# A change to a kernel

A Trainium2 kernel in raw Bass. Each change is traced through the code before it is run; then its result is given, and at the end why.

## The inputs

From the reference program:

~~~python
kernel_name = 'mk_conv_attn_hybrid_d2_conv_nchw384_r4_2e5aeb'
~~~

The reference program's inputs, by name, type and shape:

~~~text
x: float32 [32, 96, 32, 32]
L0_conv_qkv_w: float32 [96, 288]
L0_conv_proj_w: float32 [96, 96]
L0_conv_proj_b: float32 [96]
L0_conv_ln_g: float32 [96]
L0_conv_ln_b: float32 [96]
L0_conv_fc1_w: float32 [96, 384]
L0_conv_fc1_b: float32 [384]
L0_conv_fc2_w: float32 [384, 96]
L0_conv_fc2_b: float32 [96]
L1_attn_Wk: float32 [96, 96]
L1_attn_Wq: float32 [96, 96]
L1_attn_Wv: float32 [96, 96]
L1_attn_Wp: float32 [96, 96]
L1_attn_bp: float32 [96]
L1_ffn_W1: float32 [384, 96]
L1_ffn_b1: float32 [384]
L1_ffn_W2: float32 [96, 384]
L1_ffn_b2: float32 [96]
~~~

## The kernel

This version passes the check below. Parts that the changes do not touch are left out, as marked.

~~~python
import concourse.bass as bass
from concourse import mybir
from contextlib import ExitStack
import math
FP32 = mybir.dt.float32
BF16 = mybir.dt.bfloat16
U32 = mybir.dt.uint32
ALU = mybir.AluOpType
ACT = mybir.ActivationFunctionType
AX = mybir.AxisListType
BATCH, C, SIDE = 32, 96, 32
L = SIDE * SIDE
P = 128
TILES = L // P
BANK = 512
# ... lines 16 to 19 left out
HEADS, HD = 6, C // 6
ROWS = L * C // HD
NHEADS = BATCH * HEADS
PW = 3 * HD // 2
PACK = PW + HD + PW
STACK = 6 * HD
# ... lines 26 to 28 left out
NEG = -1.0e30
def _bcast(ap, axis, n):
    ap = ap.unsqueeze(axis)
    shape = list(ap.shape)
    shape[axis] = n
    return ap.broadcast_to(shape)
def _above(sem_wait, sem, value):
    if not isinstance(value, int) or value > 0:
        sem_wait(sem, value)
def _constants(nc, ctx):
    def sb(name, shape, dt=FP32):
        return ctx.enter_context(nc.sbuf_tensor(name, shape, dt))
    w = {}
    w["ident"] = sb("ident", [P, P])
    w["ident_bf"] = sb("ident_bf", [P, P], BF16)
    w["mask_queries"] = sb("mask_queries", [P, P], BF16)
# ... lines 45 to 62 left out
def prepare(nc, w, A):
    ctx = ExitStack()
    with ctx:
        def sb(name, shape, dt=FP32):
            return ctx.enter_context(nc.sbuf_tensor(name, shape, dt))
        def sem(name):
            return ctx.enter_context(nc.semaphore(name))
# ... lines 70 to 95 left out
        bank = [ctx.enter_context(nc.psum_tensor(f"prep{i}", [P, BANK], FP32)) for i in range(8)]
# ... lines 97 to 121 left out
        with nc.Block() as block:
# ... lines 123 to 129 left out
            def _(pool):
# ... lines 131 to 134 left out
                link(pool.affine_select(out=w["ident"][:, :], in_=w["ident"][:, :], compare_op=ALU.not_equal,
                                        fill=1.0, base=0, pattern=[[-1, P]], channel_multiplier=1), 2)
                link(pool.memset(w["ident_bf"][:, :], 0.0), 3)
                link(pool.affine_select(out=w["ident_bf"][:, :], in_=w["ident_bf"][:, :], compare_op=ALU.not_equal,
                                        fill=1.0, base=0, pattern=[[-1, P]], channel_multiplier=1), 4)
                link(pool.memset(w["mask_queries"][:, :], 0.0), 5)
                link(pool.affine_select(out=w["mask_queries"][:, :], in_=w["mask_queries"][:, :],
                                        compare_op=ALU.is_ge, fill=NEG, base=0, pattern=[[-1, P]],
                                        channel_multiplier=1), 6)
                n = 6
                for name, size, value in (("group_mean", GN_CH, 1.0 / GN_CH),
# ... lines 146 to 148 left out
                    link(pool.affine_select(out=v, in_=v, compare_op=ALU.is_ge, fill=0.0, base=0,
                                            pattern=[[-size, C // size], [0, size]], channel_multiplier=1), n + 2)
                    link(pool.affine_select(out=v, in_=v, compare_op=ALU.is_ge, fill=0.0, base=size - 1,
                                            pattern=[[size, C // size], [0, size]], channel_multiplier=-1), n + 3)
                    n += 3
                link(pool.memset(w["centre"][:, :], -1.0 / C), n + 1)
                link(pool.affine_select(out=w["centre"][:, :], in_=w["centre"][:, :], compare_op=ALU.not_equal,
                                        fill=1.0 - 1.0 / C, base=0, pattern=[[-1, C]], channel_multiplier=1), n + 2)
# ... lines 157 to 205 left out
            def _(pe):
# ... lines 207 to 218 left out
                for k in range(CHUNKS):
                    mm = pe.transpose(bank[7][:, k * C:(k + 1) * C], w2_raw[:, k * P:(k + 1) * P], idn[0:C, 0:C])
# ... lines 221 to 227 left out
def _pipeline(eng, body, items, stages, unroll, ahead=0):
    first = -(-(stages + 2) // unroll) * unroll
    count = (items - ahead - first) // unroll
    last = first + count * unroll
    def peeled(i):
        body(i, i % unroll, i // unroll, lambda s: 0 <= i - s < items)
    for i in range(-ahead, first):
        peeled(i)
    with eng.Fori(0, count) as k:
        for r in range(unroll):
            body(k * unroll + (first + r), r, k + first // unroll, lambda s: True)
    for i in range(last, items + stages - 1):
        peeled(i)
def _dmas(lap, slot, back, slots):
    return (lap + ((slot - back) // slots + 1)) * 16
def conv_block(nc, w, x_in, x1, rows):
    with ExitStack() as ctx:
        def sb(name, shape, dt=FP32):
            return ctx.enter_context(nc.sbuf_tensor("cb_" + name, shape, dt))
        def sem(name):
            return ctx.enter_context(nc.semaphore("cb_" + name))
        X = sb("x", [C, 2, L])
        XR = sb("x_again", [C, 2, L])
        X1 = sb("x1", [C, 2, L])
        XS = sb("xs", [C, 2, L])
# ... lines 253 to 256 left out
        QKV = sb("qkv", [P, 2, TILES, 4 * C])
# ... lines 258 to 264 left out
        KH = sb("k_hat", [P, 2, TILES, C])
        XN = sb("xn", [P, 2, TILES, C])
# ... lines 267 to 272 left out
        OH = sb("o_hat", [P, TILES, C])
        AM = sb("attn_matrix", [C, C])
        MM = sb("query_matrix", [C, C])
        XNT = sb("xn_t", [C, L])
        OHT = sb("o_hat_t", [C, L])
# ... lines 278 to 288 left out
        pq, pt, pf, po = (ctx.enter_context(nc.psum_tensor("cb_ps_" + n, [P, 2 * BANK], FP32))
                          for n in ("qkv", "turn", "hidden", "out"))
        KV, M_, G_ = po[0:C, 0:C], po[0:C, C:2 * C], po[0:C, 2 * C:2 * C + 3]
# ... lines 292 to 300 left out
        S = {n: sem(n) for n in names}
        def halves(ps):
            return ps[:, :].rearrange("p (a n) -> p a n", a=2)[:, :, 0:4 * C]
        with nc.Block() as block:
            @block.sync
            def _(sp):
                def body(i, r, lap, on):
# ... lines 308 to 326 left out
            def _(dve):
                def body(i, r, lap, on):
# ... lines 329 to 365 left out
                    if on(1):
                        dve.wait_ge(S["squares"], 2 * i)
                        dve.tensor_reduce(VS[:, :], SQ[:, :, 2 * C:3 * C], AX.X, ALU.add)
                        dve.tensor_reduce(NS[:, :, :],
                                          SQ[:, :, 0:2 * C].rearrange("p t (h d) -> p t h d", d=LIN_DIM),
                                          AX.X, ALU.add).then_inc(S["norm_sums"], 1)
# ... lines 372 to 375 left out
                        dve.tensor_tensor(XN[:, q, :, :], QKV[:, q, :, 3 * C:4 * C], _bcast(XRS[:, :], 2, C),
                                          ALU.mult).then_inc(S["xn_ready"], 1)
                        dve.tensor_tensor(KH[:, q, :, :].rearrange("p t (h d) -> p t h d", d=LIN_DIM),
                                          QKV[:, q, :, C:2 * C].rearrange("p t (h d) -> p t h d", d=LIN_DIM),
                                          _bcast(KR[:, :, :], 3, LIN_DIM), ALU.mult).then_inc(S["khat_ready"], 1)
                    if on(-1):
                        dve.wait_ge(x_loaded[q], _dmas(lap, r, -1, 2))
                        for a in range(2):
                            dve.bn_stats(STATS[:, a, :], X[:, q, a * BANK:(a + 1) * BANK]).then_inc(S["bn_parts"], 1)
                        dve.wait_ge(S["bn_parts"], 2 * i + 4)
                        _above(dve.wait_ge, S["g_done"], i + 1)
                    if on(3):
                        dve.wait_ge(S["out_done"], i - 2)
                        dve.wait_ge(xr_loaded[q], _dmas(lap, r, 3, 2))
                        _above(dve.wait_ge, x1_stored[q], _dmas(lap, r, 5, 2))
                        _above(dve.wait_ge, S["a_psum"], TILES * (i - 4))
                        dve.scalar_tensor_tensor(out=X1[:, q, :], in0=po[0:C, :], scalar=w["out_bias"][:, 0:1],
                                                 in1=XR[:, q, :], op0=ALU.add, op1=ALU.add).then_inc(S["x1_ready"], 1)
                    if on(-1):
                        dve.bn_aggr(MV[:, 0:2], STATS[:, :, :]).then_inc(S["bn_done"], 1)
                        dve.wait_ge(S["bn_done"], i + 2)
                        dve.scalar_tensor_tensor(out=MV[:, 2:3], in0=MV[:, 0:1], scalar=MV[:, 0:1], in1=MV[:, 1:2],
                                                 op0=ALU.mult, op1=ALU.add).then_inc(S["mv_ready"], 1)
                    if on(2):
                        dve.wait_ge(S["u_done"], i - 1)
                        dve.wait_ge(S["qv_ready"], i - 1)
                        _above(dve.wait_ge, S["ohat_ready"], i - 2)
# ... lines 403 to 406 left out
                    if on(0):
# ... lines 408 to 410 left out
                        _above(dve.wait_ge, S["u_done"], i - 1)
                        dve.tensor_scalar(XS[:, r, :], X[:, r, :], GS[:, 0:1], GV[:, 2:3], ALU.subtract,
                                          ALU.mult).then_inc(S["xs_ready"], 1)
                _pipeline(dve, body, BATCH, 7, 2, ahead=1)
            @block.gpsimd
            def _(pool):
                def body(i, r, lap, on):
                    q = (r + 1) % 2
                    if on(3):
                        pool.wait_ge(S["o_scale"], i - 2)
                        _above(pool.wait_ge, S["oht_psum"], i - 3)
                        pool.tensor_tensor(OH[:, :, :].rearrange("p t (h d) -> p (t h) d", d=LIN_DIM),
                                           O[:, :, :].rearrange("p t (h d) -> p (t h) d", d=LIN_DIM),
                                           _bcast(OI[:, :], 2, LIN_DIM), ALU.mult).then_inc(S["ohat_ready"], 1)
                    if on(5):
                        pool.wait_ge(S["a_scale"], i - 4)
                        _above(pool.wait_ge, rows_stored[q], _dmas(lap, r, 7, 2))
                        v = PK[:, q, :, PW:PW + HD].bitcast(FP32).rearrange("p (t j) d -> p t j d", j=HEADS)
                        pool.tensor_tensor(v, AQKV[:, q, :, 2 * C:3 * C].rearrange("p t (j d) -> p t j d", d=HD),
                                           _bcast(_bcast(ASC[:, q, :], 2, HEADS), 3, HD),
                                           ALU.mult).then_inc(S["v_ready"], 1)
                        pool.wait_ge(S["high_ready"], i - 4)
                        _above(pool.wait_ge, S["low_ready"], i - 5)
                        pool.tensor_tensor(AR1[:, :, :, :], AQK[:, :, :, :], part(q, 0),
                                           ALU.subtract).then_inc(S["rest_ready"], 1)
                    if on(1):
                        pool.wait_ge(S["norm_roots"], 2 * i)
                        pool.tensor_tensor(QV[:, q, :, :].rearrange("p t (h d) -> p t h d", d=LIN_DIM),
                                           QKV[:, q, :, 2 * C:3 * C].rearrange("p t (h d) -> p t h d", d=LIN_DIM),
                                           _bcast(NR[:, q, :, 0:8], 3, LIN_DIM), ALU.mult).then_inc(S["qv_ready"], 1)
                    if on(5):
                        pool.tensor_tensor(part(q, 1), AQK[:, :, :, :], part(q, 0),
                                           ALU.subtract).then_inc(S["mid_ready"], 1)
                _pipeline(pool, body, BATCH, 7, 2)
            @block.scalar
            def _(act):
                def body(i, r, lap, on):
# ... lines 448 to 451 left out
                    if on(2):
                        act.wait_ge(S["xnt_psum"], i - 1)
                        act.activation(XNT[:, :], pt[0:C, :], ACT.Copy).then_inc(S["xnt_ready"], 1)
# ... lines 455 to 461 left out
                    if on(1):
                        for t in range(TILES):
                            act.wait_ge(S["qkv_psum"], 8 * (i - 1) + t + 1)
                            act.activation(QKV[:, q, t, :], pq[:, (t % 2) * BANK:(t % 2) * BANK + 4 * C],
                                           ACT.Copy).then_inc(S["qkv_copied"], 1)
# ... lines 467 to 470 left out
                    if on(3):
                        act.wait_ge(S["oht_psum"], i - 2)
                        act.activation(OHT[:, :], pt[0:C, :], ACT.Copy).then_inc(S["oht_ready"], 1)
                    if on(5):
                        act.wait_ge(S["qk_ready"], i - 4)
                        _above(act.wait_ge, rows_stored[q], _dmas(lap, r, 7, 2))
                        act.activation(part(q, 0), AQK[:, :, :, :], ACT.Copy).then_inc(S["high_ready"], 1)
# ... lines 478 to 486 left out
                    if on(2):
                        for k in range(CHUNKS):
                            for a in range(2):
                                act.wait_ge(S["fc1_psum"], 6 * (i - 2) + 2 * k + a + 1)
                                act.activation(HT[:, r, k, a * BANK:(a + 1) * BANK], pf[:, a * BANK:(a + 1) * BANK],
                                               ACT.Silu, bias=w["fc1_bias"][:, k:k + 1]).then_inc(S["hid_ready"], 1)
                    if on(4):
                        for t in range(TILES):
                            act.wait_ge(S["a_psum"], TILES * (i - 4) + t + 1)
                            if t == 0:
                                _above(act.wait_ge, S["v_ready"], i - 5)
                                _above(act.wait_ge, S["a_sums"], i - 4)
                            act.activation(AQKV[:, r, t, :], pq[:, (t % 2) * BANK:(t % 2) * BANK + 3 * C], ACT.Copy)
                            act.activation(ASQ[:, t, :], pq[:, (t % 2) * BANK + 3 * C:(t % 2) * BANK + 4 * C],
                                           ACT.Square).then_inc(S["a_copied"], 1)
                _pipeline(act, body, BATCH, 7, 2)
            @block.tensor
            def _(pe):
                def hidden(i, k):
                    for a in range(2):
                        if k:
                            pe.wait_ge(S["hid_ready"], 6 * (i - 2) + 2 * k + a - 1)
                        pe.matmul(pf[:, a * BANK:(a + 1) * BANK], w["fc1"][:, k * P:(k + 1) * P],
                                  XNT[:, a * BANK:(a + 1) * BANK], start=True, stop=True).then_inc(S["fc1_psum"], 1)
                def body(i, r, lap, on):
                    q = (r + 1) % 2
                    if on(2):
                        pe.wait_ge(S["xn_ready"], i - 1)
                        _above(pe.wait_ge, S["oht_ready"], i - 3)
                        for t in range(TILES):
                            mm = pe.transpose(pt[0:C, t * P:(t + 1) * P], XN[:, r, t, :], w["ident"][:, :])
                        mm.then_inc(S["xnt_psum"], 1)
# ... lines 519 to 521 left out
                    if on(2):
                        for t in range(TILES):
                            mm = pe.matmul(KV, KH[:, r, t, :], QKV[:, r, t, 2 * C:3 * C], start=(t == 0),
                                           stop=(t == TILES - 1))
                        mm.then_inc(S["kv_done"], 1)
# ... lines 527 to 530 left out
                    if on(1):
                        pe.wait_ge(S["xs_ready"], i)
                        for t in range(TILES):
# ... lines 534 to 539 left out
                            pe.matmul(pq[:, (t % 2) * BANK:(t % 2) * BANK + 4 * C], XS[:, q, t * P:(t + 1) * P],
# ... lines 541 to 545 left out
                    if on(3):
# ... lines 547 to 549 left out
                        for t in range(TILES):
                            mm = pe.transpose(pt[0:C, t * P:(t + 1) * P], OH[:, t, :], w["ident"][:, :])
                        mm.then_inc(S["oht_psum"], 1)
                    if on(2):
                        pe.wait_ge(S["xnt_ready"], i - 1)
                        _above(pe.wait_ge, S["o_ready"], i - 2)
                        hidden(i, 0)
                    if on(3):
                        if on(2):
                            pe.wait_ge(S["m_ready"], i - 1)
                        for a in range(2):
                            half = slice(a * BANK, (a + 1) * BANK)
                            for k in range(CHUNKS):
                                pe.matmul(po[0:C, half], w["fc2"][:, k, :], HT[:, q, k, half], start=(k == 0),
                                          stop=False)
                            if a == 0:
                                pe.wait_ge(S["oht_ready"], i - 2)
                            mm = pe.matmul(po[0:C, half], w["proj"][:, :], OHT[:, half], start=False, stop=True)
                        mm.then_inc(S["out_done"], 1)
                    if on(2):
                        hidden(i, 1)
                        hidden(i, 2)
                    if on(4):
                        for t in range(TILES):
                            if t >= 2:
                                pe.wait_ge(S["a_copied"], 8 * (i - 4) + t - 1)
                            elif on(1):
                                pe.wait_ge(S["qkv_copied"], 8 * (i - 1) + t + 7)
                            elif on(5):
                                pe.wait_ge(S["a_copied"], 8 * (i - 5) + t + 7)
                            pe.matmul(pq[:, (t % 2) * BANK:(t % 2) * BANK + 4 * C], X1[:, r, t * P:(t + 1) * P],
                                      w["w_attn"][:, :], start=True, stop=True).then_inc(S["a_psum"], 1)
                    if on(2):
                        pe.wait_ge(S["m_ready"], i - 1)
                        pe.wait_ge(S["hid_ready"], 6 * (i - 1))
                        for t in range(TILES):
                            c0 = (t // 4) * BANK + (t % 4) * C
                            mm = pe.matmul(pf[:, c0:c0 + C], XS[:, r, t * P:(t + 1) * P], MM[:, :], start=True,
                                           stop=True)
                        mm.then_inc(S["u_done"], 1)
                _pipeline(pe, body, BATCH, 7, 2)
def _score_units():
    half = TILES // 2
    units = [[(kb, kb, 1) for kb in range(half)], [(kb, kb, 1) for kb in range(half, TILES)]]
    units += [[(kb, half, half)] for kb in range(half)]
    units += [[(kb, kb + 1, half - 1 - kb), (TILES - 2 - kb, TILES - 1 - kb, kb + 1)] for kb in range(half - 1)]
    return units
def _quarter(qb):
    half = TILES // 2
    return qb if qb < half else TILES - 1 - qb
def causal_attention(nc, w, rows, att):
# ... lines 601 to 620 stand in the diff
        def pb(name, shape, dt=FP32):
            return ctx.enter_context(nc.psum_tensor("at_ps_" + name, shape, dt))
        def sem(name):
            return ctx.enter_context(nc.semaphore("at_" + name))
        ST = sb("stacks", [P, SLOTS, TILES, PACK], U32)
        SPREAD = sb("spread", [P, SLOTS, 2, TILES, P], BF16)
        TURNED = sb("turned", [P, SLOTS, 2, TILES, P], BF16)
# ... lines 628 to 636 stand in the diff
        RC = sb("recip", [P, TILES])
# ... lines 638 to 655 stand in the diff
        with nc.Block() as block:
            @block.sync
# ... lines 658 to 679 stand in the diff
            def _(pool):
                pool.memset(V[:, :, :, HD:VW], 0.0).then_inc(S["zeros_set"], 1)
                pool.wait_ge(S["zeros_set"], 1)
                pool.memset(V[:, :, :, HD:HD + 1], 1.0)
                pool.memset(SPREAD[:, :, :, :, STACK:P], 0.0).then_inc(S["ends_set"], 1)
                pool.wait_ge(S["ends_set"], 1)
                pool.memset(SPREAD[:, :, 0, :, STACK:STACK + 2], 1.0)
# ... lines 687 to 692 stand in the diff
                        _above(pool.wait_ge, turned_in[r], _dmas(lap, r, SLOTS, SLOTS))
                        v = ST[:, r, :, PW:PW + HD].bitcast(FP32)
                        pool.tensor_tensor(V[:, r, :, 0:HD], v, ONE[:, :, :].broadcast_to([P, TILES, HD]), ALU.mult)
                        k, q = ST[:, r, :, 0:PW], ST[:, r, :, PW + HD:PACK]
                        ks, qs = (SPREAD[:, r, m, :, 0:STACK].bitcast(U32) for m in range(2))
                        h = HD // 2
                        pool.tensor_copy(ks[:, :, 0:3 * h], k)
                        pool.tensor_copy(ks[:, :, 3 * h:5 * h], k[:, :, 0:2 * h])
                        pool.tensor_copy(ks[:, :, 5 * h:6 * h], k[:, :, 0:h])
                        pool.tensor_copy(qs[:, :, 0:3 * h].rearrange("p t (m d) -> p t m d", m=3),
                                         q[:, :, 0:h].rearrange("p t (m d) -> p t m d", m=1)
                                         .broadcast_to([P, TILES, 3, h]))
                        pool.tensor_copy(qs[:, :, 3 * h:5 * h].rearrange("p t (m d) -> p t m d", m=2),
# ... lines 706 to 750 stand in the diff
                        mm = pe.matmul(pk[:, bank_k, c0:c0 + n * P], KT[:, slot, kb * P:(kb + 1) * P],
                                       QT[:, slot, q0 * P:(q0 + n) * P], start=(c0 == 0), stop=True,
                                       skip_group_check=True)
                        c0 += n * P
                    mm.then_inc(S["k_scores"], 1)
                def values(h, slot, v):
                    u = (v + DIAG) % NU
                    if u < DIAG:
                        pe.wait_ge(S["masked"], h + 1)
                    else:
                        pe.wait_ge(S["probs"], NU * h + u + 1)
                    if v == 0:
                        _above(pe.wait_ge, S["out_copied"], h - 1)
                    probs = DP[:, slot % 2, u, :] if u < DIAG else PR[:, u - DIAG, :]
                    c0 = 0
# ... lines 766 to 863 stand in the diff
    with ExitStack() as ctx:
        def sb(name, shape, dt=FP32):
            return ctx.enter_context(nc.sbuf_tensor("ff_" + name, shape, dt))
        def sem(name):
            return ctx.enter_context(nc.semaphore("ff_" + name))
        AR = sb("att_rows", [P, 2, TILES, C])
        X1 = sb("x1", [C, 2, L])
        AT = sb("att_t", [C, L])
        X2 = sb("x2", [C, GB, L])
        SQ = sb("squares", [P, TILES, C])
        VS = sb("var_sums", [P, TILES])
        VR = sb("var_roots", [P, TILES])
        SCALE = sb("scale", [P, TILES])
        XN = sb("xn", [P, 2, TILES, C])
        XNT = sb("xn_t", [C + 1, L])
        Y1 = sb("hidden", [P, GB, CHUNKS, L])
        Y2 = sb("ffn", [C, GB, L])
        OUT = sb("out", [C, 2, L])
        G1, G2 = sb("max1", [P, GB * CHUNKS]), sb("max2", [C, GB])
        ROW = sb("row_of_ones", [1, P])
        M1, M2 = sb("group_max1", [P, 4]), sb("group_max2", [C, 4])
        pt, py, pc, pf = (ctx.enter_context(nc.psum_tensor("ff_ps_" + n, [P, 2 * BANK], FP32))
                          for n in ("turn", "out", "centred", "hidden"))
        xc = pc[:, :].rearrange("p (a n) -> p a n", a=2)[:, :, 0:4 * C]
        a_loaded = [sem(f"att_loaded{i}") for i in range(2)]
        x_loaded = [sem(f"x1_loaded{i}") for i in range(2)]
        stored = [sem(f"stored{i}") for i in range(2)]
        names = ("ones_set att_turned att_copied y_done x2_ready xc_done squares var_sums var_roots scale xn_ready "
                 "xn_turned xnt_ready y1_psum y1_copied y1_max max1 all_max1 scale1 gelu h_ready y2_psum y2_ready "
                 "y2_max max2 all_max2 scale2 limited out_ready").split()
        S = {n: sem(n) for n in names}
        def groups(eng, body):
            body(0, lambda j: j, GB)
            with eng.Fori(1, GROUPS) as g:
                body(g, lambda j: g * GB + j, GB)
            body(GROUPS, lambda j: GROUPS * GB + j, REST)
        def first(g):
            return isinstance(g, int) and g == 0
        with nc.Block() as block:
            @block.sync
            def _(sp):
                def load(j, entry):
                    sp.dma_start(AR[:, j % 2, :, :], att[entry].rearrange("(t p) c -> p t c", p=P)
                                 ).then_inc(a_loaded[j % 2], 16)
                    sp.dma_start(X1[:, j % 2, :], x1[entry]).then_inc(x_loaded[j % 2], 16)
                def body(g, n, size):
                    for j in range(GB):
                        if not first(g):
                            sp.wait_ge(S["out_ready"], n(j + 1) - GB)
                            sp.dma_start(y_out[n(j) - GB], OUT[:, j % 2, :]).then_inc(stored[j % 2], 16)
                        if size == GB:
                            sp.wait_ge(S["att_turned"], n(j + 1))
                            sp.wait_ge(S["x2_ready"], n(j + 1))
                            load(j, n(j + 2))
                    if size == REST:
                        for j in range(REST):
                            sp.wait_ge(S["x2_ready"], n(j + 1))
                            sp.dma_start(y_out[n(j)], X2[:, j, :]).then_inc(stored[j % 2], 16)
                load(0, 0)
                load(1, 1)
                groups(sp, body)
                for r in range(2):
                    sp.wait_ge(stored[r], 16 * (BATCH // 2))
            @block.tensor
            def _(pe):
                pe.wait_ge(S["ones_set"], 2)
                def body(g, n, size):
                    full = size == GB
                    def hidden(j, k):
                        for a in range(2):
                            if k or j:
                                pe.wait_ge(S["y1_copied"], 6 * n(j) + 2 * k + a - 1)
                            pe.matmul(pf[:, a * BANK:(a + 1) * BANK], w["w1"][:, k * P:(k + 1) * P],
                                      XNT[:, a * BANK:(a + 1) * BANK], start=True, stop=True
# ... lines 938 to 943 left out
                    def spread_max(M, name, all_name, g):
                        parts = M.shape[0]
                        pe.wait_ge(S[name], 2 * g + 2)
                        pe.matmul(pc[0:parts, BANK:BANK + 1], ROW[:, 0:parts], M[0:1, 1:2], start=True, stop=True
                                  ).then_inc(S[all_name], 1)
                    for j in range(size + 2):
                        if full and j >= 2:
                            pe.wait_ge(S["xn_ready"], n(j - 1))
                            for t in range(TILES):
                                mm = pe.transpose(pt[0:C, t * P:(t + 1) * P], XN[:, j % 2, t, :], w["ident"][:, :])
                            mm.then_inc(S["xn_turned"], 1)
                        if full and 1 <= j <= size:
                            pe.wait_ge(S["x2_ready"], n(j))
                            for t in range(TILES):
                                c0 = (t // 4) * BANK + (t % 4) * C
                                mm = pe.matmul(pc[:, c0:c0 + C], X2[:, j - 1, t * P:(t + 1) * P], w["centre"][:, :],
                                               start=True, stop=True)
                            mm.then_inc(S["xc_done"], 1)
                        if j < size:
# ... lines 963 to 965 left out
                            for t in range(TILES):
                                mm = pe.transpose(pt[0:C, t * P:(t + 1) * P], AR[:, j % 2, t, :], w["ident"][:, :])
                            mm.then_inc(S["att_turned"], 1)
# ... lines 969 to 973 left out
                        if j < size:
# ... lines 975 to 979 left out
                            for a in range(2):
                                half = slice(a * BANK, (a + 1) * BANK)
                                mm = pe.matmul(py[0:C, half], w["wp"][:, :], AT[:, half], start=True, stop=True)
                            mm.then_inc(S["y_done"], 1)
# ... lines 984 to 992 left out
                    for j in range(size):
# ... lines 994 to 996 left out
                        for k in range(CHUNKS):
                            pe.wait_ge(S["h_ready"], 3 * n(j) + k + 1)
                            for a in range(2):
                                half = slice(a * BANK, (a + 1) * BANK)
                                mm = pe.matmul(banks[0:C, half], w["w2"][:, k, :], Y1[:, j, k, half], start=(k == 0),
                                               stop=(k == CHUNKS - 1))
                        mm.then_inc(S["y2_psum"], 1)
                groups(pe, body)
            @block.scalar
            def _(act):
                def body(g, n, size):
                    full = size == GB
                    for j in range(size + 2):
                        if full and j >= 2:
                            act.wait_ge(S["xn_turned"], n(j - 1))
                            act.activation(XNT[0:C, :], pt[0:C, :], ACT.Copy).then_inc(S["xnt_ready"], 1)
                        if j < size:
                            act.wait_ge(S["att_turned"], n(j + 1))
                            act.activation(AT[:, :], pt[0:C, :], ACT.Copy).then_inc(S["att_copied"], 1)
# ... lines 1016 to 1022 left out
                        if full and j >= 2:
                            for k in range(CHUNKS):
                                for a in range(2):
                                    act.wait_ge(S["y1_psum"], 6 * n(j - 2) + 2 * k + a + 1)
                                    act.activation(Y1[:, j - 2, k, a * BANK:(a + 1) * BANK],
# ... lines 1028 to 1042 left out
            def _(dve):
                dve.memset(ROW[:, :], 1.0).then_inc(S["ones_set"], 1)
                dve.memset(XNT[C:C + 1, :], 1.0).then_inc(S["ones_set"], 1)
                def group_scale(g, entry, peak, maxima, M, name, all_name, scale_name):
                    dve.wait_ge(S[peak], entry)
                    dve.tensor_reduce(M[:, 0:1], maxima[:, :], AX.X, ALU.max).then_inc(S[name], 1)
                    dve.wait_ge(S[all_name], 2 * g + 1)
                    dve.tensor_reduce(M[0:1, 1:2], pc[0:1, 0:M.shape[0]], AX.X, ALU.max).then_inc(S[name], 1)
# ... lines 1051 to 1055 left out
                def body(g, n, size):
# ... lines 1057 to 1062 left out
                    def output(j):
# ... lines 1064 to 1066 left out
                        if j >= 2:
                            dve.wait_ge(stored[j % 2], (g * (GB // 2) + (j // 2 - GB // 2)) * 16)
                        dve.scalar_tensor_tensor(out=OUT[:, j % 2, :], in0=Y2[:, j, :], scalar=-LIMIT,
                                                 in1=X2[:, j, :], op0=ALU.max, op1=ALU.add
                                                 ).then_inc(S["out_ready"], 1)
# ... lines 1072 to 1074 left out
                    for j in range(max(size + 2, GB)):
                        if not first(g) and j < GB:
                            output(j)
                        if full and 1 <= j <= size:
                            q = (j - 1) % 2
                            dve.wait_ge(S["squares"], n(j))
                            dve.tensor_reduce(VS[:, :], SQ[:, :, :], AX.X, ALU.add).then_inc(S["var_sums"], 1)
# ... lines 1082 to 1089 left out
                        if j < size:
                            dve.wait_ge(S["y_done"], n(j + 1))
                            if not first(g):
                                dve.wait_ge(S["out_ready"], n(j + 1) - GB)
# ... lines 1094 to 1147 left out
~~~

## The check

Each version is built for the chip and then run in the instruction-level simulator with its race detector on. The run must end, and the outputs must be finite and agree with the reference within bounds. A version can fail by a data race, a semaphore race, a deadlock, NaN or inf, wrong values, a read of memory that it has not written, or a refusal by the build. The simulator fills memory that was never written with NaN and refuses most reads of bytes that still belong to an earlier tile.

## Change 1, to the kernel above

~~~diff
--- before.py
+++ after.py
@@ -601,20 +601,23 @@
     scale = C ** -0.5
     UNITS = _score_units()
     NU = len(UNITS)
-    QUNITS = [(qb, k0, min(BANK, (qb + 1) * P - k0)) for qb in range(TILES)
-              for k0 in range(0, (qb + 1) * P, BANK)]
-    NQ = len(QUNITS)
-    SLOTS = 4
     DIAG = 2
+    HALF = TILES // 2
     RING = NU - DIAG
+    SLOTS = 6
     BATCH_UNITS = 3
-    QBANKS, KBANKS = 3, 2
-    LAG = 4
-    VALUES_LAG = LAG + 2
-    MAX_TURN, OUT_TURN = 3, 8
+    KBANKS = 2
+    QBANKS = 4
+    QROWS = [(7, 0), (6, 2), (5, 0), (4, 2), (3, 0), (2, 1), (1, 2), (0, 3)]
+    QFREE = [-2, 0, 1, 2, 3, 3, 4, 4]
+    NQ = len(QROWS)
+    QSTEP = [0, 1, 2, 3, 5, 6, 7, 8]
+    LAG = 8
+    VALUES_LAG = LAG + 4
+    MAX_TURN, MAX_COPY, MAX_SEND = 3, 3, 4
+    OUT_COPY, OUT_TURN = 4, 6
+    OUT_QROW = 6
     VW = 32
-    OUT_QUNIT = -(-NQ * (OUT_TURN + 1) // NU) - 1
-    HALF = TILES // 2
     with ExitStack() as ctx:
         def sb(name, shape, dt=FP32):
             return ctx.enter_context(nc.sbuf_tensor("at_" + name, shape, dt))
@@ -628,9 +631,9 @@
         V = sb("v", [P, SLOTS, TILES, VW])
         KT = TURNED[:, :, 0, :, :].rearrange("p s t n -> p s (t n)")
         QT = TURNED[:, :, 1, :, :].rearrange("p s t n -> p s (t n)")
-        MX = sb("unit_max", [P, 2, TILES, 2])
-        NM = sb("neg_max", [P, TILES])
-        MP = sb("max_parts", [P, TILES, 32], BF16)
+        NM = sb("neg_max", [P, 2, TILES])
+        MP = sb("max_parts", [P, 2, 8 * TILES], BF16)
+        MT = sb("max_rows", [2 * TILES, 2, P], BF16)
         PR = sb("probs", [P, RING, BANK])
         DP = sb("diag_probs", [P, 2, DIAG, BANK])
         TICK = sb("tick", [P, 2])
@@ -638,18 +641,18 @@
         ONE = sb("one", [P, 1, 1])
         OT = sb("out_t", [P, 2 * P])
         AT = sb("att", [P, SLOTS, TILES, HD])
-        pq = pb("queries", [P, QBANKS, BANK])
+        pq = pb("queries", [P, QBANKS * BANK])
         pk = pb("keys", [P, KBANKS, BANK])
-        pv = pb("values", [P, 2, BANK])
+        pv = pb("values", [P, 2, 2 * P])
         bank = pb("turn", [P, BANK])
-        turned = bank[:, :].bitcast(BF16)
-        out_t = [pv[:, i, 0:2 * P] for i in range(2)]
+        max_ps = bank[:, 2 * P:2 * P + P // 2].bitcast(BF16)
         out_ps = bank[:, 0:2 * P].rearrange("p (t d) -> p t d", d=VW)
         loaded = [sem(f"loaded{i}") for i in range(SLOTS)]
         stored = [sem(f"stored{i}") for i in range(SLOTS)]
         turned_in = [sem(f"turned_in{i}") for i in range(SLOTS)]
-        names = ("zeros_set one_set ends_set masked max_set parts_set spread q_scores unit_max head_max "
-                 "max_high max_parts max_turned max_ready k_scores probs values out_copied out_turned recip out_ready").split()
+        max_in = [sem(f"max_in{i}") for i in range(SLOTS)]
+        names = ("zeros_set one_set ends_set parts_set masked spread q_scores row_max max_high max_parts max_turned "
+                 "max_copied k_scores probs values out_copied out_turned recip out_ready").split()
         S = {n: sem(n) for n in names}
         src = rows.rearrange("b l (j n) -> (b l j) n", n=PACK).rearrange("(h t p) n -> h p t n", t=TILES, p=P)
         dst = att.rearrange("b l (j d) -> (b l j) d", d=HD).rearrange("(h t p) d -> h p t d", t=TILES, p=P)
@@ -658,22 +661,21 @@
             def _(sp):
                 def body(i, r, lap, on):
                     if on(0):
-                        _above(sp.wait_ge, S["spread"], i)
+                        _above(sp.wait_ge, S["spread"], i - SLOTS + 1)
                         sp.dma_start(ST[:, r, :, :], src[i]).then_inc(loaded[r], 16)
                     if on(1):
                         q = (r - 1) % SLOTS
-                        if not on(0):
-                            sp.wait_ge(S["spread"], i)
+                        sp.wait_ge(S["spread"], i)
                         sp.dma_start_transpose(TURNED[:, q, :, :, :].rearrange("p m t n -> p (m t) n"),
                                                SPREAD[:, q, :, :, :].rearrange("p m t n -> p (m t n)")
                                                ).then_inc(turned_in[q], 16)
-                    if on(5):
-                        q = (r - 5) % SLOTS
-                        sp.wait_ge(S["out_ready"], i - 4)
-                        sp.dma_start(dst[i - 5][:, 0:HALF, :], AT[:, q, 0:HALF, :]).then_inc(stored[q], 16)
-                        sp.dma_start(dst[i - 5][:, HALF:TILES, :], AT[:, q, TILES - 1:HALF - 1:-1, :]
+                    if on(6):
+                        q = (r - 6) % SLOTS
+                        sp.wait_ge(S["out_ready"], i - 5)
+                        sp.dma_start(dst[i - 6][:, 0:HALF, :], AT[:, q, 0:HALF, :]).then_inc(stored[q], 16)
+                        sp.dma_start(dst[i - 6][:, HALF:TILES, :], AT[:, q, TILES - 1:HALF - 1:-1, :]
                                      ).then_inc(stored[q], 16)
-                _pipeline(sp, body, NHEADS, 6, SLOTS)
+                _pipeline(sp, body, NHEADS, 7, SLOTS)
                 for r in range(SLOTS):
                     sp.wait_ge(stored[r], 2 * 16 * (NHEADS // SLOTS))
             @block.gpsimd
@@ -687,6 +689,14 @@
                 pool.memset(ONE[:, :, :], 1.0).then_inc(S["one_set"], 1)
                 pool.wait_ge(S["one_set"], 1)
                 def body(i, r, lap, on):
+                    if on(4):
+                        slot = (r - 4) % SLOTS
+                        pool.wait_ge(S["probs"], NU * (i - 4) + DIAG)
+                        pool.tensor_tensor(TICK[:, slot % 2:slot % 2 + 1], ONE[:, :, 0], ONE[:, :, 0], ALU.mult)
+                        blocks = DP[:, slot % 2, :, :].rearrange("p u (t n) -> p (u t) n", n=P)
+                        pool.affine_select(out=blocks, in_=blocks, compare_op=ALU.is_ge, fill=0.0, base=0,
+                                           pattern=[[0, TILES], [1, P]], channel_multiplier=-1
+                                           ).then_inc(S["masked"], 1)
                     if on(0):
                         pool.wait_ge(loaded[r], _dmas(lap, r, 0, SLOTS))
                         _above(pool.wait_ge, S["values"], NU * (i - SLOTS + 1))
@@ -706,45 +716,36 @@
                                          q[:, :, h:2 * h].rearrange("p t (m d) -> p t m d", m=1)
                                          .broadcast_to([P, TILES, 2, h]))
                         pool.tensor_copy(qs[:, :, 5 * h:6 * h], q[:, :, 2 * h:3 * h]).then_inc(S["spread"], 1)
-                    if on(3):
-                        slot = (r - 3) % SLOTS
-                        pool.wait_ge(S["probs"], NU * (i - 3) + DIAG)
-                        pool.tensor_tensor(TICK[:, slot % 2:slot % 2 + 1], ONE[:, :, 0], ONE[:, :, 0], ALU.mult)
-                        blocks = DP[:, slot % 2, :, :].rearrange("p u (t n) -> p (u t) n", n=P)
-                        pool.affine_select(out=blocks, in_=blocks, compare_op=ALU.is_ge, fill=0.0, base=0,
-                                           pattern=[[0, TILES], [1, P]], channel_multiplier=-1
-                                           ).then_inc(S["masked"], 1)
-                _pipeline(pool, body, NHEADS, 5, SLOTS)
+                _pipeline(pool, body, NHEADS, 7, SLOTS)
             @block.tensor
             def _(pe):
-                def turn_max(h, bank_read):
+                def turn_max(h, slot):
                     pe.wait_ge(S["max_parts"], h + 1)
-                    bank_read()
-                    for t in range(TILES):
-                        mm = pe.transpose(turned[96:128, t * P:(t + 1) * P], MP[:, t, :], w["ident_bf"][:, :])
-                    mm.then_inc(S["max_turned"], 1)
-                def turn_out(h, bank_read):
+                    _above(pe.wait_ge, S["max_copied"], h)
+                    pe.transpose(max_ps[0:8 * TILES, :], MP[:, slot % 2, :], w["ident_bf"][:, :]
+                                 ).then_inc(S["max_turned"], 1)
+                def turn_out(h):
                     pe.wait_ge(S["out_copied"], h + 1)
-                    bank_read()
+                    _above(pe.wait_ge, S["out_ready"], h)
                     for a in range(2):
                         mm = pe.transpose(bank[:, a * P:(a + 1) * P], OT[:, a * P:(a + 1) * P], w["ident"][:, :])
                     mm.then_inc(S["out_turned"], 1)
                 def query_scores(h, r, lap, u):
                     slot = (r - 2) % SLOTS
-                    qb, k0, n = QUNITS[u]
+                    qb, b0 = QROWS[u]
                     if u == 0:
                         pe.wait_ge(turned_in[slot], _dmas(lap, r, 2, SLOTS))
-                    _above(pe.wait_ge, S["unit_max"], NQ * h + u - QBANKS + 1)
-                    diag = k0 + n == (qb + 1) * P
-                    mm = pe.matmul(pq[:, u % QBANKS, 0:n], QT[0:STACK, slot, qb * P:(qb + 1) * P],
-                                   KT[0:STACK, slot, k0:k0 + n], start=True, stop=True)
-                    if diag:
-                        mm = pe.matmul(pq[:, u % QBANKS, n - P:n], w["ident_bf"][:, :], w["mask_queries"][:, :],
-                                       start=False, stop=True, skip_group_check=True)
-                    mm.then_inc(S["q_scores"], 1)
-                def key_scores(h, slot, u):
+                    _above(pe.wait_ge, S["row_max"], NQ * h + QFREE[u])
+                    n = (qb + 1) * P
+                    for k0 in range(0, n, BANK):
+                        m = min(BANK, n - k0)
+                        pe.matmul(pq[:, b0 * BANK + k0:b0 * BANK + k0 + m], QT[0:STACK, slot, qb * P:n],
+                                  KT[0:STACK, slot, k0:k0 + m], start=True, stop=True)
+                    pe.matmul(pq[:, b0 * BANK + n - P:b0 * BANK + n], w["ident_bf"][:, :], w["mask_queries"][:, :],
+                              start=False, stop=True, skip_group_check=True).then_inc(S["q_scores"], 1)
+                def key_scores(h, slot, lands, u):
                     if u == 0:
-                        pe.wait_ge(S["max_ready"], h + 1)
+                        pe.wait_ge(max_in[slot], lands)
                     _above(pe.wait_ge, S["probs"], NU * h + u - KBANKS + 1)
                     bank_k, c0 = (slot * NU + u) % KBANKS, 0
                     for kb, q0, n in UNITS[u]:
@@ -766,98 +767,85 @@
                     for kb, q0, n in UNITS[u]:
                         for qb in range(q0, q0 + n):
                             row, col = VW * _quarter(qb), P * (qb // HALF)
-                            mm = pe.matmul(out_t[slot % 2][row:row + VW, col:col + P], V[:, slot, kb, :],
+                            mm = pe.matmul(pv[row:row + VW, slot % 2, col:col + P], V[:, slot, kb, :],
                                            probs[:, c0:c0 + P],
                                            start=(v == 0), stop=True, skip_group_check=True)
                             c0 += P
                     mm.then_inc(S["values"], 1)
                 def body(i, r, lap, on):
-                    def out_read():
-                        _above(pe.wait_ge, S["out_ready"], i - 4)
-                    def max_read():
-                        if on(3):
-                            pe.wait_ge(S["max_ready"], i - 2)
-                        else:
-                            out_read()
-                    nq = 0
                     for u in range(NU):
                         if u == MAX_TURN and on(3):
-                            turn_max(i - 3, out_read)
+                            turn_max(i - 3, (r - 3) % SLOTS)
                         if on(2):
-                            want = -(-NQ * (u + 1) // NU)
-                            while nq < want:
-                                query_scores(i - 2, r, lap, nq)
-                                nq += 1
-                        back = 3 if u >= LAG else 4
+                            for nq in range(NQ):
+                                if QSTEP[nq] == u:
+                                    query_scores(i - 2, r, lap, nq)
+                        back, k = 3 - (u - LAG) // NU, (u - LAG) % NU
                         if on(back):
-                            key_scores(i - back, (r - back) % SLOTS, (u - LAG) % NU)
-                        back = 3 if u >= VALUES_LAG else 4
-                        v = (u - VALUES_LAG) % NU
+                            key_scores(i - back, (r - back) % SLOTS, _dmas(lap, r, back, SLOTS), k)
+                        back, v = 3 - (u - VALUES_LAG) // NU, (u - VALUES_LAG) % NU
                         if on(back) and v % BATCH_UNITS == BATCH_UNITS - 1:
-                            for w in range(v - BATCH_UNITS + 1, v + 1):
-                                values(i - back, (r - back) % SLOTS, w)
-                        if u == OUT_TURN and on(4):
-                            turn_out(i - 4, max_read)
-                _pipeline(pe, body, NHEADS, 5, SLOTS)
+                            for x in range(v - BATCH_UNITS + 1, v + 1):
+                                values(i - back, (r - back) % SLOTS, x)
+                        if u == OUT_TURN and on(5):
+                            turn_out(i - 5)
+                _pipeline(pe, body, NHEADS, 7, SLOTS)
             @block.scalar
             def _(act):
                 def body(i, r, lap, on):
                     for u in range(NU):
-                        back = 3 if u >= LAG else 4
+                        back, k = 3 - (u - LAG) // NU, (u - LAG) % NU
                         if on(back):
-                            v = (u - LAG) % NU
-                            act.wait_ge(S["k_scores"], NU * (i - back) + v + 1)
-                            slot = (r - back) % SLOTS
-                            if v < DIAG:
-                                if v == 0:
-                                    _above(act.wait_ge, S["values"], NU * (i - back - 1))
-                                probs = DP[:, slot % 2, v, :]
+                            h, slot = i - back, (r - back) % SLOTS
+                            act.wait_ge(S["k_scores"], NU * h + k + 1)
+                            if k < DIAG:
+                                if k == 0:
+                                    _above(act.wait_ge, S["values"], NU * (h - 1))
+                                probs = DP[:, slot % 2, k, :]
                             else:
-                                _above(act.wait_ge, S["values"], NU * (i - back - 1) + v - DIAG + 1)
-                                probs = PR[:, v - DIAG, :]
-                            act.activation(probs, pk[:, (slot * NU + v) % KBANKS, :], ACT.Exp,
+                                _above(act.wait_ge, S["values"], NU * (h - 1) + k - DIAG + 1)
+                                probs = PR[:, k - DIAG, :]
+                            act.activation(probs, pk[:, (slot * NU + k) % KBANKS, :], ACT.Exp,
                                            scale=scale).then_inc(S["probs"], 1)
-                        if u == OUT_TURN - 2 and on(4):
-                            act.wait_ge(S["values"], NU * (i - 3))
-                            act.activation(OT[:, :], out_t[r % 2], ACT.Copy).then_inc(S["out_copied"], 1)
-                _pipeline(act, body, NHEADS, 5, SLOTS)
+                        if u == MAX_COPY and on(3):
+                            act.wait_ge(S["max_turned"], i - 2)
+                            _above(act.wait_ge, max_in[(r - 5) % SLOTS], _dmas(lap, r, 5, SLOTS))
+                            act.activation(MT[:, (r - 3) % 2, :], max_ps[0:2 * TILES, :], ACT.Copy
+                                           ).then_inc(S["max_copied"], 1)
+                        if u == MAX_SEND and on(3):
+                            q = (r - 3) % SLOTS
+                            act.wait_ge(S["max_copied"], i - 2)
+                            act.dma_start(QT[STACK:STACK + 2, q, :], MT[:, q % 2, :]).then_inc(max_in[q], 16)
+                        if u == OUT_COPY and on(5):
+                            act.wait_ge(S["values"], NU * (i - 4))
+                            act.activation(OT[:, :], pv[:, (r - 5) % 2, :], ACT.Copy).then_inc(S["out_copied"], 1)
+                _pipeline(act, body, NHEADS, 7, SLOTS)
             @block.vector
             def _(dve):
-                dve.memset(MX[:, :, :, :], -3.0e38).then_inc(S["max_set"], 1)
                 dve.memset(MP[:, :, :], 0.0).then_inc(S["parts_set"], 1)
-                dve.wait_ge(S["max_set"], 1)
                 dve.wait_ge(S["parts_set"], 1)
                 def body(i, r, lap, on):
-                    for u, (qb, k0, n) in enumerate(QUNITS):
+                    for u, (qb, b0) in enumerate(QROWS):
                         if on(2):
                             dve.wait_ge(S["q_scores"], NQ * (i - 2) + u + 1)
-                            dve.tensor_reduce(MX[:, r % 2, qb, k0 // BANK:k0 // BANK + 1], pq[:, u % QBANKS, 0:n], AX.X,
-                                              ALU.max).then_inc(S["unit_max"], 1)
-                        if u == 0 and on(3):
-                            dve.wait_ge(S["head_max"], i - 2)
-                            _above(dve.wait_ge, S["max_turned"], i - 3)
-                            dve.tensor_copy(MP[:, :, 0], NM[:, :]).then_inc(S["max_high"], 1)
-                        if u == 1 and on(3):
-                            dve.wait_ge(S["max_high"], i - 2)
-                            dve.tensor_tensor(MP[:, :, 1], NM[:, :], MP[:, :, 0],
-                                              ALU.subtract).then_inc(S["max_parts"], 1)
-                        if u == 3 and on(3):
-                            dve.wait_ge(S["max_turned"], i - 2)
-                            dve.tensor_copy(QT[96:128, (r - 3) % SLOTS, :], turned[96:128, :]
-                                            ).then_inc(S["max_ready"], 1)
-                        if u == OUT_QUNIT and on(4):
-                            dve.wait_ge(S["out_turned"], i - 3)
+                            dve.tensor_reduce(NM[:, r % 2, qb:qb + 1], pq[:, b0 * BANK:b0 * BANK + (qb + 1) * P], AX.X,
+                                              ALU.max, negate=True).then_inc(S["row_max"], 1)
+                        if u == OUT_QROW and on(5):
+                            q = (r - 5) % SLOTS
+                            dve.wait_ge(S["out_turned"], i - 4)
                             dve.reciprocal(RC[:, :], out_ps[:, :, HD]).then_inc(S["recip"], 1)
-                            dve.wait_ge(S["recip"], i - 3)
-                            _above(dve.wait_ge, stored[r], 2 * _dmas(lap, r, 8, SLOTS))
-                            dve.tensor_tensor(AT[:, r, :, :], out_ps[:, :, 0:HD], _bcast(RC[:, :], 2, HD),
+                            dve.wait_ge(S["recip"], i - 4)
+                            _above(dve.wait_ge, stored[q], 2 * _dmas(lap, r, 5 + SLOTS, SLOTS))
+                            dve.tensor_tensor(AT[:, q, :, :], out_ps[:, :, 0:HD], _bcast(RC[:, :], 2, HD),
                                               ALU.mult).then_inc(S["out_ready"], 1)
                     if on(2):
-                        dve.wait_ge(S["unit_max"], NQ * (i - 1))
-                        _above(dve.wait_ge, S["max_parts"], i - 2)
-                        dve.tensor_reduce(NM[:, :], MX[:, r % 2, :, :], AX.X, ALU.max,
-                                          negate=True).then_inc(S["head_max"], 1)
-                _pipeline(dve, body, NHEADS, 5, SLOTS)
+                        dve.wait_ge(S["row_max"], NQ * (i - 1))
+                        _above(dve.wait_ge, S["max_turned"], i - 3)
+                        dve.tensor_copy(MP[:, r % 2, 0:TILES], NM[:, r % 2, :]).then_inc(S["max_high"], 1)
+                        dve.wait_ge(S["max_high"], i - 1)
+                        dve.tensor_tensor(MP[:, r % 2, TILES:2 * TILES], NM[:, r % 2, :], MP[:, r % 2, 0:TILES],
+                                          ALU.subtract).then_inc(S["max_parts"], 1)
+                _pipeline(dve, body, NHEADS, 7, SLOTS)
 def project_and_ffn(nc, w, att, x1, y_out):
     LIMIT = QB - QEPS
     REST = BATCH - GROUPS * GB
~~~

### Trace

1. The hunks, in order.
   - Constants: SLOTS 4→6, QROWS/QFREE/QSTEP replace QUNITS, LAG is 8, VALUES_LAG is 12, and there are new MAX_*/OUT_* steps.
   - Tiles: NM and MP get two parities, MT is new, and MX is gone.
   - PSUM: pq is four banks flat, pv is `[P, 2, 2 * P]`, and max_ps sits in `bank`. max_in semaphores are new.
   - SP: the load wait, the transpose wait, and stores at stage 6.
   - Pool: the mask moves to stage 4, ahead of the spread.
   - PE: turn_max, turn_out, whole query rows, a key wait on max_in, and shifted lags.
   - ACT: the maxima copy, the maxima DMA, and the output copy at stage 5.
   - DVE: one reduction per row, and the split maxima at the body's end.

2. Sizes. HD=16, PACK=64, STACK=96, NU=9, RING=7 and NHEADS=192. PSUM: pq 4 banks, pk 2, pv 2·256·4 = 2048 bytes = 1 bank, `bank` 1, for a total of 8. SBUF growth is two slots of 2048+4096+4096+1024+512 bytes, about 23 KiB; the attention slots then hold about 69 KiB, PR 14 KiB and DP 8 KiB. The size of w is in left-out lines, so no full total is formed.

3. Pipeline: first = ceil(9/6)·6 = 12, count = 30, last = 192, and the peeled tail is 192..197. Head 191 is stored at i=197. Each `stored[r]` ends at 2·16·32, which matches the final wait.

4. Is ST overwritten early? The load of head i waits for spread ≥ i−5, so head i−6, the slot's last user, has been spread. Pool's V and SPREAD writes wait for values ≥ 9(i−5), meaning heads through i−6, and for turned_in of the same slot. The next transpose into TURNED follows that spread. This closes.

5. Query banks. Row 0 (7,0) uses banks 0,1; the previous head last used them at indices 4 and 5, so it needs 8h−2, and QFREE[0]=−2. Row 1 (6,2) needs index 7, value 8h+0. Row 2 needs 1, row 3 needs 2, rows 4 and 5 need 3, and rows 6 and 7 need 4. All equal QFREE. Each matmul spans at most 512 columns of one bank, and the mask matmul adds into the last 128 columns just written.

6. Do the maxima reach the right rows? MP columns 0..7 hold the high parts and 8..15 the low parts; the rest are zero from the memset. The transpose writes 64 partitions by 128 bf16 columns, exactly the width of max_ps. MT keeps 16 rows. The DMA sends `MT[:, q % 2, :]`, 16×128, into `QT[STACK:STACK + 2, q, :]`, 2×1024. In row-major order rows 0..7 fill partition 96 and rows 8..15 fill partition 97, under the ones in KT. Both sides hold 2048 elements, and the 16 partitions of MT are legal. Whether the builder takes unlike shapes of equal size is not in the printed lines.

7. MT reuse: at i=5, head 2 waits on `max_in[0]` for `_dmas(0,5,5,6)`=16, head 0's send; at i=3 the value is 0 and is skipped. The parity of heads i−3 and i−5 agrees. In PE, u=8 gives back 3, k=0 and lands for head i−3, whose send is issued at ACT step 4. The next increment of that semaphore is six heads later, behind ACT's own wait on it, so no mixed increment appears.

8. The shared `bank`: turn_max lost its bank_read wait. Can PE write max_ps while DVE reads out_ps? turn_max(i−3) waits for max_parts ≥ i−2, incremented at the end of DVE body i−1, after that body's out_ps read of head i−6. ScalarE and VectorE queues are strict FIFO by the Trainium skill's TensorE page. turn_out(i−5) waits for out_copied ≥ i−4, incremented at ACT step 4 after the max_ps read at step 3. The removed waits are therefore replaced by these two chains.

9. Probability buffers. ACT step u=0..7 handles head i−4 with k=u+1; u=8 starts head i−3 at k=0. PR slot k−2 waits for values ≥ 9(h−1)+k−1, which includes its reader. DP waits for heads through h−2. pk alternates correctly, since (5·9+8)%2=1 is followed by 0.

10. Deadlock: ACT u=3 needs PE u=3, and PE u=8 needs the send from ACT u=4. ACT u=4 needs head i−5's values, issued by PE at u=2; those need the mask of head i−5 from the previous Pool body. DVE row 6 needs turn_out at PE u=6. No cycle appears.

11. The shrunken pv. Before, `pb("values", [P, 2, BANK])` gave each head parity its own bank; now both parities lie in one 2 KiB bank. PE schedule: u=2 issues v=6..8 of head i−5, and u=5 issues v=0..2 of head i−4. ACT copies head i−5 with `act.activation(OT[:, :], pv[:, (r - 5) % 2, :], ACT.Copy)` at u=4, over all four quadrants. Does anything hold PE u=5 until that copy ends?

12. Take i=20. The copy reads head 15, parity 1, after values ≥ 144, and then raises out_copied to 16. PE's first value of head 16 carries `_above(pe.wait_ge, S["out_copied"], h - 1)`, which is 15: only head 14 must be copied. Its other wait, for v=0, is probs ≥ 9·16+3=147. Key scores at u=5 (k=6) wait for probs ≥ 149, which is k=4 at ACT u=3. The copy follows k=5 (count 150) in ACT's order. The query row at u=5 waits only for DVE row maxima of head 18. turn_out, which waits for out_copied ≥ 16, comes at u=6. So nothing orders the head-16 matmuls after the head-15 copy.

13. The bytes differ, columns 0..255 against 256..511, so old data is not overwritten, and start at v=0 clears only bits of a finished head. The bank and the quadrants are the same. The Trainium skill's PSUM page says a TensorE write and a ScalarE read of one bank × quadrant at the same time collide, disjoint columns included. Timing does not separate them: ACT still has a 512-column Exp before the copy, while PE has about one query row and one key unit before the values.

14. Weighing: slots, query banks, maxima and the shared turn bank close. The unordered access is the pv bank in every steady trip, PE writing one parity while ACT reads the other. The forecast is a PSUM bank conflict, reported as a race. The remaining doubt is whether the detector treats disjoint columns of one bank as a conflict, and the DMA's unlike shapes.

Verdict before the run: it fails with a data race (chance of passing: 30 in 100).

### Result

The version failed with a data race.

~~~text
PsumBankConflict: PSUM bank conflict (core 0): Activation READ(at_ps_values) and the earlier PE WRITE(at_ps_values) both use PSUM bank 6, partitions 0-31, and nothing orders them: the earlier instruction is PE instruction #2226 and engine Activation is only synchronized with PE instructions through #2210.
Prior Instruction I-4541 :  PE Matmult out=[dt.float32@at_ps_values_set+384:[[512, 32], [1, 128]]] in=[dt.float32@at_probs_set+1408:[[3584, 128], [1, 128]], dt.float32@at_v_set+320:[[1536, 128], [1, 32]]] start_tensor_calc=False stop_tensor_calc=True tile_size=(128, 32) tile_position=(0, 0)  update:S[at_values]++1
Current Instruction I-6586 : ACT Activation wait:S[at_values]>=9 out=[dt.float32@at_out_t_set:[[256, 128], [1, 256]]] in=[dt.float32@at_ps_values_set:[[512, 128], [1, 256]], 0, 1, 0] func=ActivationFunctionType.Copy  update:S[at_out_copied]++1
~~~

## Trying a fix

Steps 11 to 13 found this: #2226 is head 1's v=2 matmul, unordered against head 0's copy (values>=9). With both parities in one pv bank, v=0 must wait for head h-1's copy. Restoring BANK-wide parities would need nine PSUM banks.

~~~diff
--- before.py
+++ after.py
@@ -762,5 +762,5 @@
                         pe.wait_ge(S["probs"], NU * h + u + 1)
                     if v == 0:
-                        _above(pe.wait_ge, S["out_copied"], h - 1)
+                        _above(pe.wait_ge, S["out_copied"], h)
                     probs = DP[:, slot % 2, u, :] if u < DIAG else PR[:, u - DIAG, :]
                     c0 = 0
~~~

Count h puts head h-1's copy before every value matmul of head h. The copy at ACT u=4 needs only PE work through u=4, and the wait stands at PE u=5; turn_out already waits for the same count at u=6, so no cycle appears. No memory is added. The main risk is a later fault that this early stop, at head 0's copy, hid; the output turn and its stores remain untested. Chance of passing: 88 in 100.

The patched version passed the check.

The run confirms that the raised wait closes the conflict with no deadlock or second fault; the patched version was not run on a chip. It cures the fault. The wait holds the value matmuls at PE u=5, and all of PE's work after them, until the copy ends, so head h's first value matmuls no longer overlap head h-1's copy. The two parities in `pv` remain, but they no longer allow that overlap.

## Why change 1 failed

The Trainium skill's PSUM page decides it: TensorE writing while ScalarE reads one bank × quadrant collides, even at disjoint columns. Before the change `[P, 2, BANK]` gave each parity its own bank, so the `h - 1` wait only had to protect the head two back. A chip that overlaps the two accesses raises an error and can return wrong reads, so it would be harmed too.

The trace in hindsight. The forecast was right, and steps 11 to 13 decided it. The message shows for heads 1 and 0 what step 12 traced for heads 16 and 15.

Step 2 left the SBUF total open because of left-out lines; step 6 left open the DMA between 16×128 and 2×1024. The failing build reached simulation, and the patched version keeps the DMA line and passed, which settles both for the check. Step 14's doubt about disjoint columns is settled by the message. Step 8 rests on in-order queues; the message does not test it, and the passing run found no race there.

To carry over. When PSUM buffers that alternated between banks are packed into one bank, recheck every wait that allowed the next buffer's matmuls to start before the previous buffer's copy ended: that wait, or another chain, must now order the two wherever they share a bank and quadrant, even if the columns are disjoint.
